# Stacked graph attention, convolution and relation layers with expert feed-forward blocks

A Trainium2 kernel in raw Bass, and a series of changes to it. Each change is traced through the code, then its result is given.

The sync engine streams weight chunks into `w_in`; ScalarE rounds each into `w_hi`, VectorE (tiles 0 to 2) and GPSIMD (tiles 3 to 5) put the remainder in `w_lo`, and the tensor engine multiplies the parts as three products in `mm3`. The counts of `w_full`, `w_high`, `w_low` and `w_used` carry a chunk from load to last use. Each attention layer runs eight heads (`up`, `spread`, `turn`, `attend`, `down`) and one last pass; `scores` on VectorE and `attend` on ScalarE build the softmax that `turn` transposes through `bank[7]`. Beside each head, one batch of edges goes through `batch_keys` and `batch_rows`, and GPSIMD adds its rows into the DRAM `table`. Counting semaphores with computed targets order everything.

## The inputs

The reference program's inputs, by name, type and shape:

~~~text
x: float32 [256, 768]
src: int32 [8192]
dst: int32 [8192]
edge_type_34: int32 [8192]
L0_gnn_W1: float32 [768, 6144]
L0_gnn_a_src1: float32 [8, 768]
L0_gnn_a_dst1: float32 [8, 768]
L0_gnn_b1: float32 [6144]
L0_gnn_W2: float32 [6144, 768]
L0_gnn_a_src2: float32 [1, 768]
L0_gnn_a_dst2: float32 [1, 768]
L0_gnn_b2: float32 [768]
L0_ffn_fc1_w: float32 [96, 768]
L0_ffn_fc1_b: float32 [96]
L0_ffn_fc2_w: float32 [768, 96]
L0_ffn_fc2_b: float32 [768]
L0_ffn_gate_pair: float32 [6, 2, 768]
L0_ffn_atom_in_w: float32 [5, 96, 768]
L0_ffn_atom_in_b: float32 [5, 96]
L0_ffn_atom_out_w: float32 [5, 768, 96]
L0_ffn_atom_out_b: float32 [5, 768]
L0_ffn_balance_bias: float32 [6, 2]
L1_gnn_W1: float32 [768, 6144]
L1_gnn_a_src1: float32 [8, 768]
L1_gnn_a_dst1: float32 [8, 768]
L1_gnn_b1: float32 [6144]
L1_gnn_W2: float32 [6144, 768]
L1_gnn_a_src2: float32 [1, 768]
L1_gnn_a_dst2: float32 [1, 768]
L1_gnn_b2: float32 [768]
L1_ffn_W1: float32 [512, 768]
L1_ffn_b1: float32 [512]
L1_ffn_W2: float32 [768, 512]
L1_ffn_b2: float32 [768]
L1_ffn_Wo: float32 [768, 768]
L1_ffn_bo: float32 [768]
L1_ffn_gamma: float32 [768]
L1_ffn_beta: float32 [768]
L2_gnn_W: float32 [768, 768]
L2_gnn_b: float32 [768]
L2_ffn_router_w: float32 [768, 8]
L2_ffn_router_b: float32 [8]
L2_ffn_w1: float32 [8, 768, 64]
L2_ffn_w2: float32 [8, 768, 64]
L2_ffn_w3: float32 [8, 64, 768]
L3_gnn_W_rel: float32 [34, 768, 768]
L3_gnn_W_root: float32 [768, 768]
L3_gnn_b_rgcn: float32 [768]
L3_gnn_W_gcn: float32 [768, 768]
L3_gnn_b_gcn: float32 [768]
L3_ffn_Wr: float32 [768, 8]
L3_ffn_br: float32 [8]
L3_ffn_W1: float32 [8, 768, 96]
L3_ffn_b1: float32 [8, 96]
L3_ffn_W2: float32 [8, 96, 768]
L3_ffn_b2: float32 [8, 768]
L3_ffn_ln_g: float32 [768]
L3_ffn_ln_b: float32 [768]
~~~

## The kernel

This version passes the check below. Parts that the changes do not touch are left out, as marked.

~~~python
from contextlib import ExitStack, contextmanager
import numpy as np
import concourse.bass as bass
from concourse import mybir
FP32 = mybir.dt.float32
BF16 = mybir.dt.bfloat16
FP32R = mybir.dt.float32r
INT32 = mybir.dt.int32
UINT32 = mybir.dt.uint32
ALU = mybir.AluOpType
ACT = mybir.ActivationFunctionType
AX = mybir.AxisListType
P = 128
N = 256
M = N // P
D = 768
K = D // P
E = 8192
ET = E // P
G = 4
RING = 3
HEADS = 8
REL = 34
HALF = D // 2
NONE = -1.0e30
LN_EPS = 1e-5
DUMP = REL * N
ROWS = DUMP + 2 * N
NCLS, ATOMS, FH = 6, 5, 96
INNER = 512
EXP2, HID2 = 8, 64
EXP3, HID3 = 8, 96
class Steps:
    def __init__(self, eng, sem):
        self.eng, self.sem, self.base, self.n = eng, sem, 0, 0
    def __call__(self, ins):
        ins.then_inc(self.sem, 1)
        self.n += 1
        self.eng.wait_ge(self.sem, self.base + self.n)
    @contextmanager
    def loop(self, first, last, each):
        before = self.n
        with self.eng.Fori(first, last) as i:
            self.base, self.n = (i - first) * each + before, 0
            yield i
            assert self.n == each, self.n
        self.base, self.n = 0, before + (last - first) * each
def gnn_ffn_kernel(nc, t):
    ctx = ExitStack()
    with ctx:
        def sb(name, shape, dt=FP32):
            return ctx.enter_context(nc.sbuf_tensor(name, shape, dt))
        def sem(name):
            return ctx.enter_context(nc.semaphore(name))
# ... lines 55 to 130 left out
        def batches(buf):
            return buf[:, 0:RING * G * N // 2].bitcast(BF16).rearrange("p (a g n) -> p a g n", a=RING, g=G)
        all_src, all_dst = batches(spare), batches(a_bc[:, :, :].rearrange("p a n -> p (a n)"))
        hrow = prob[0:FH + 1, 0, :]
        bank = [ctx.enter_context(nc.psum_tensor(f"bank{i}", [P, 512], FP32)) for i in range(8)]
        table = nc.dram_tensor("table", (ROWS, N), FP32, kind="Internal").ap()
# ... lines 137 to 169 left out
        def nth(c):
            return c - 1 if c < C_GAT[1] else c - 3
        NTH_GAT = (0, 18)
        SHAPES = {C_FFN0: (P, (3, 3), (ATOMS + 1) * FH), C_FFN0 + 1: (FH + 1, (3, 3), D), C_FFN1: (P, (3, 3), INNER),
                  C_FFN1 + 1: (P, (3, 1), D), C_FFN2: (P, (3, 3), INNER), C_FFN2 + 1: (P, (3, 3), INNER),
                  C_FFN2 + 2: (P, (3, 1), D), C_FFN3 + 1: (HID3 + 1, (3, 3), D), C_FFN3 + 2: (HID3 + 1, (1, 1), D)}
        WHOLE = (P, (3, 3), D)
        def used(c):
            return c + 3
        NCONST = 7
        LD_MID = {1: 16 * 3, 2: 16 * 6, 3: 16 * 11}
        def row_tiles(dram, n):
            return dram.rearrange("(k p) n -> p k n", p=n)
        def flat(ap):
            return ap.rearrange("p a b -> p (a b)")
        NODE_BANKS = [[(3, 0, 512, 0), (5, 0, 256, 512)], [(6, 0, 512, 0), (7, 0, 256, 512)]]
        SUM_BANKS = [[(0, 0, 512, 0), (2, 0, 256, 512)], [(1, 0, 512, 0), (2, 256, 512, 512)]]
        HT3 = [[flat(ap[0:HID3 + 1, 2 * j:2 * j + 2, :]) for ap in (hid_hi, hid_lo)] for j in range(3)] + \
              [[ap[0:HID3 + 1, 0, 0:512] for ap in (h_hi, h_lo)]]
        ZT = [flat(ap[0:FH + 1, 2:6, :])[:, 0:ATOMS * P] for ap in (hid_hi, hid_lo)]
        REL_A = [alpha, prob]
        REL_T = [(hid_hi, hid_lo), (xT_hi, xT_lo)]
        block = ctx.enter_context(nc.Block())
        @block.sync
        def _(sp):
# ... lines 195 to 197 left out
            def load(n, dram, shape=WHOLE):
                rows_, tiles, cols = shape
                for p in range(2):
                    sp.wait_ge(w_high[p], n)
                    sp.wait_ge(w_low[p], n)
                    sp.dma_start(w_in[0:rows_, p, 0:tiles[p], 0:cols],
                                 row_tiles(dram, rows_)[:, p * tiles[0]:p * tiles[0] + tiles[p], :]).then_inc(w_full[p], 16)
            def load_chunk(c, dram):
                load(nth(c), dram, SHAPES.get(c, WHOLE))
            def gat(layer):
                w1, w2, n0 = t[f"L{layer}_gnn_W1"], t[f"L{layer}_gnn_W2"], NTH_GAT[layer]
                load(n0 + 1, w1[:, 0:D])
                if layer == 0:
                    sp.wait_ge(zeroed, 1)
                    sp.dma_start(table.rearrange("(p t) n -> p t n", p=P),
                                 zrow[:, :].unsqueeze(1).to_broadcast([P, ROWS // P, N])).then_inc(cleared, 16)
                with sp.Fori(0, HEADS - 1) as h:
                    load(h * 2 + (n0 + 2), w1[:, bass.ds((h + 1) * D, D)])
                    load(h * 2 + (n0 + 3), w2[bass.ds(h * D, D), :])
                load(n0 + 2 * HEADS, w2[(HEADS - 1) * D:HEADS * D, :])
# ... lines 218 to 240 left out
        def _(pool):
# ... lines 242 to 245 left out
            pool.memset(hat[:, :], 1.0).then_inc(w_used, 2)
            pool.memset(first[:, :], 0.0).then_inc(b_taken, 1)
            for p in range(2):
                pool.memset(small[:, p:p + 1], 0.0).then_inc(w_high[p], 1)
                pool.memset(small[:, 2 + p:3 + p], 0.0).then_inc(w_low[p], 1)
            step(pool.memset(ident[:, :], 0.0))
            step(pool.memset(tril[:, :], 1.0))
# ... lines 253 to 256 left out
            pool.iota(iota[:, :], pattern=[[1, N]], base=0, channel_multiplier=0,
                      allow_small_or_imprecise_dtypes=True).then_inc(consts, 1)
            pool.iota(pcol[:, :], pattern=[[0, 1]], base=DUMP, channel_multiplier=1,
                      allow_small_or_imprecise_dtypes=True).then_inc(consts, 1)
            pool.iota(iota8[:, :], pattern=[[1, 8]], base=-8, channel_multiplier=0,
                      allow_small_or_imprecise_dtypes=True).then_inc(consts, 1)
            def low(n, half, shape=WHOLE):
                rows_, tiles, cols = shape
                pool.wait_ge(w_high[1], n + 1)
                pool.tensor_tensor(w_lo[0:rows_, half, 3:3 + tiles[1], 0:cols], w_in[0:rows_, 1, 0:tiles[1], 0:cols],
                                   w_hi[0:rows_, half, 3:3 + tiles[1], 0:cols].bitcast(FP32), ALU.subtract).then_inc(w_low[1], 1)
            def low_chunk(c):
                low(nth(c), c % 2, SHAPES.get(c, WHOLE))
            def index(b):
                pool.wait_ge(e_added, b * (16 * G) + 16)
                pool.wait_ge(b_first, b + 1)
                step(pool.tensor_tensor(row_f[:, :], spill[:, bass.ds(b * G, G)], first[:, :], ALU.mult))
                step(pool.tensor_tensor(row_f[:, :], row_f[:, :], key[:, bass.ds(b * G, G)], ALU.add))
                pool.sem_inc(b_turn, 1)
                step(pool.tensor_copy(row_i[:, :], row_f[:, :]))
                pool.sem_inc(b_taken, 1)
            def add(b, g):
                pool.wait_ge(b_kept, b * 2 + (g // 2 + 1))
                pool.wait_ge(e_added, b * (16 * G) + (16 * g + 16))
                pool.sem_inc(b_turn, 1)
                pool.indirect_dma_start(
                    out=table, out_offset=bass.IndirectOffsetOnAxis(ap=row_i[:, g:g + 1], axis=0),
                    in_=rows[:, g, :], in_offset=None, compute_op=ALU.add).then_inc(e_added, 16)
            def batch(b):
                index(b)
                for g in range(G):
                    add(b, g)
            def gat(layer):
                c0, n0, b0 = C_GAT[layer], NTH_GAT[layer], layer * HEADS
                def head(h):
                    low(h * 2 + (n0 + 2), 0)
                    batch(h + (b0 - 1))
                    low(h * 2 + (n0 + 3), 1)
                for half in range(2):
                    low(n0 + 2 + half, half)
                with step.loop(1, HEADS - 1, 3) as h:
                    head(h)
                low(n0 + 2 * HEADS, 1)
                low_chunk(c0 + 18)
                batch(HEADS - 2 + b0)
                low_chunk(c0 + 19)
                batch(HEADS - 1 + b0)
            low(1, 0)
            pool.wait_ge(consts, NCONST)
            step(pool.tensor_copy(dump_i[:, :], pcol[:, :]))
            pool.wait_ge(cleared, 16)
            pool.indirect_dma_start(
                out=table, out_offset=bass.IndirectOffsetOnAxis(ap=dump_i[:, :], axis=0),
                in_=zrow[:, :], in_offset=None, compute_op=ALU.add).then_inc(e_added, 16)
            gat(0)
            low(NTH_GAT[1] + 1, 0)
            gat(1)
            for c in range(C_FFN1 + 2, C_REL):
                low_chunk(c)
            with pool.Fori(0, REL // 2) as i:
                for half in range(2):
                    low(i * 2 + (nth(C_REL) + half), half)
            for c in range(C_GCN3, C_FFN3 + 3):
                low_chunk(c)
        @block.tensor
        def _(pe):
            def mm(out, lhsT, rhs, start=True, stop=True, **kw):
                return pe.matmul(out, lhsT, rhs, start=start, stop=stop, **kw)
            def mm3(outs, lhsT, start, stop, **kw):
                for a in range(2):
                    for out, rhs in outs:
                        for b in range(2 - a):
                            last = mm(out, lhsT[a], rhs[b], start and a + b == 0, stop and a == 1, **kw)
                return last
            def part(hi, lo, *idx):
                return hi[idx], lo[idx]
            def weights(n):
                for p in range(2):
                    pe.wait_ge(w_low[p], n + 1)
            def chunk(c):
                weights(nth(c))
            def seed(banks):
                for b in banks:
                    last = mm(bank[b][:, :], zero[:, 0:P], zero[:, :], True, False, skip_group_check=True)
                return last
            def transposed(i):
                for m in range(M):
                    pe.wait_ge(ln_xn, 2 * i + m + 1)
                    for j in range(3):
                        for k in (2 * j, 2 * j + 1):
                            last = pe.transpose(bank[3 + j][:, (k % 2) * N + m * P:(k % 2) * N + (m + 1) * P],
                                                xn[:, m, k * P:(k + 1) * P], ident[:, :])
                        if m == M - 1:
                            last.then_inc(ln_t, 1)
                pe.wait_ge(ln_low, 3 * i + 3)
            def nodes(m, banks, lhs, rhs):
                n = len(lhs)
                for k in range(n):
                    last = mm3([(bank[b][:, c0:c1], rhs(k, o, o + c1 - c0)) for (b, c0, c1, o) in banks[m]],
                               lhs[k], k == 0, k == n - 1)
                return last
            def add(m, lhs, rhs, end=False):
                n = len(lhs)
                for k in range(n):
                    last = mm3([(bank[b][:, c0:c1], rhs(k, o, o + c1 - c0)) for (b, c0, c1, o) in SUM_BANKS[m]],
                               lhs[k], False, end and k == n - 1, skip_group_check=True)
                return last
            def node_tile(hi, lo, m, ks):
                return [(hi[:, k, m * P:(m + 1) * P], lo[:, k, m * P:(m + 1) * P]) for k in range(ks)]
            def of_w(half, rows_=P):
                return lambda k, c0, c1: (w_hi[0:rows_, half, k, c0:c1], w_lo[0:rows_, half, k, c0:c1])
            def of_h(sm, c0, c1):
                return h_hi[:, sm, c0:c1], h_lo[:, sm, c0:c1]
            def batch_keys(b):
                pe.wait_ge(b_hot, b + 1)
                for g in range(G):
                    last = mm(bank[7][:, g * P:(g + 1) * P], ones[:, :], kdiag[:, g, :])
                last.then_inc(b_key, 1)
            def batch_rows(b, j, to=7):
                pe.wait_ge(b_same, b + 1)
                if j == 1 and to == 7:
                    pe.wait_ge(b_kept, b * 2 + 1)
                for g in range(2):
                    last = mm(bank[to][:, g * N:(g + 1) * N], same[:, 2 * j + g, :], osrc[:, 2 * j + g, :])
                last.then_inc(b_rows, 1)
            def spread(u):
                pe.wait_ge(scored, u + 1)
                for m in range(M):
                    last = mm(bank[7][:, m * P:(m + 1) * P], scal[:, m:m + 1].to_broadcast([P, P]), ident[:, :])
                last.then_inc(src_row, 1)
            def turn(u):
                pe.wait_ge(normed, u + 1)
                for sm in range(M):
                    for m in range(M):
                        last = pe.transpose(bank[7][:, sm * N + m * P:sm * N + (m + 1) * P], alpha[:, m, sm * P:(sm + 1) * P], ident[:, :])
                last.then_inc(aT_mm, 1)
            def parts_kept(u):
                pe.wait_ge(aT_low, u + 1)
                pe.wait_ge(h_low, u + 1)
            def gat(layer, between=lambda: None):
                c0, n0, b0 = C_GAT[layer], NTH_GAT[layer], layer * HEADS
                def up(h, n, first=False):
                    for m, banks in ((0, (5, 6)), (1, (3, 4))):
                        if not first:
                            pe.wait_ge(z_kept, (h + HEADS * layer) * 3 + (-2 if m == 0 else 0))
                        if m == 1:
                            between() if first else batch_rows(h + (b0 - 1), 0)
                        for k in range(K):
                            if m == 0 and k % 3 == 0:
                                pe.wait_ge(w_low[k // 3], n + 1)
                            last = mm3([(bank[banks[j]][:, 0:HALF], part(w_hi, w_lo, slice(0, P), 0, k, slice(j * HALF, (j + 1) * HALF)))
                                        for j in range(2)],
                                       part(xT_hi, xT_lo, slice(0, P), k, slice(m * P, (m + 1) * P)), k == 0, k == K - 1)
                        last.then_inc(*((h_mm, 1) if m == 0 else (w_used, 2 if first else 1)))
                    if not first:
                        batch_rows(h + (b0 - 1), 1)
                def down(h, n, i0, i1, last_head=False):
                    for i in range(i0, i1):
                        m, k = i // K, i % K
                        if m == 0 and k % 2 == 0:
                            pe.wait_ge(hid_low, (h + HEADS * layer) * 3 + (k // 2 + 1))
                        if m == 0 and k % 3 == 0:
                            pe.wait_ge(w_low[k // 3], n + 1)
                        last = mm3([(bank[b][:, c0_:c1], of_w(1)(k, o, o + c1 - c0_)) for (b, c0_, c1, o) in SUM_BANKS[m]],
                                   part(hid_hi, hid_lo, slice(0, P), k, slice(m * P, (m + 1) * P)), False,
                                   last_head and k == K - 1, skip_group_check=True)
                    if i1 == M * K:
                        last.then_inc(w_used, 2 if last_head else 1)
                def attend(h):
                    for j, b in enumerate((5, 3, 4)):
                        for k in (2 * j, 2 * j + 1):
                            for sm in range(M):
                                last = mm3([(bank[b][:, (k % 2) * N:(k % 2 + 1) * N], part(aT_hi, aT_lo, slice(0, P), sm))],
                                           of_h(sm, k * P, (k + 1) * P), sm == 0, sm == M - 1)
                        last.then_inc(att_mm, 1)
                up(0, n0 + 1, True)
                pe.wait_ge(*((e_mask, 1) if layer == 0 else (b_kept, 2 * b0)))
                seed((0, 1, 2))
                spread(9 * layer)
                turn(9 * layer)
                parts_kept(9 * layer)
                attend(0)
                with pe.Fori(1, HEADS) as h:
                    batch_keys(h + (b0 - 1))
                    up(h, h * 2 + n0)
                    down(h - 1, h * 2 + (n0 + 1), 0, 3)
                    pe.wait_ge(b_kept, h * 2 + 2 * b0)
                    spread(h + 9 * layer)
                    down(h - 1, h * 2 + (n0 + 1), 3, 11)
                    turn(h + 9 * layer)
                    down(h - 1, h * 2 + (n0 + 1), 11, M * K)
                    parts_kept(h + 9 * layer)
                    attend(h)
                batch_keys(HEADS - 1 + b0)
                down(HEADS - 1, n0 + 2 * HEADS, 0, M * K, True)
                pe.wait_ge(b_same, HEADS + b0)
                spread(HEADS + 9 * layer)
                pe.wait_ge(h_high, (HEADS + 9 * layer) * 4 + 4)
                for j in range(2):
                    batch_rows(HEADS - 1 + b0, j, to=j)
                turn(HEADS + 9 * layer)
                parts_kept(HEADS + 9 * layer)
                for m in range(M):
                    nodes(m, NODE_BANKS, [part(aT_hi, aT_lo, slice(0, P), sm, slice(m * P, (m + 1) * P)) for sm in range(M)],
                          of_h).then_inc(att2_mm, 1)
            pe.wait_ge(consts, NCONST)
            seed((0,)).then_inc(e_used, RING)
            transposed(0)
            def count():
                def count_batch(b, a):
                    pe.wait_ge(e_hot, b + 1)
                    for g in range(G):
                        for m in range(M):
                            last = mm(bank[0][:, m * N:(m + 1) * N], all_dst[:, a, g, m * P:(m + 1) * P], all_src[:, a, g, :],
                                      False, False, skip_group_check=True)
                    last.then_inc(e_used, 1)
                with pe.Fori(0, ET // G // RING) as i:
                    for a in range(RING):
                        count_batch(i * RING + a, a)
                for a in range(ET // G % RING):
                    count_batch(ET // G // RING * RING + a, a)
                mm(bank[0][:, :], zero[:, 0:P], zero[:, :], False, True, skip_group_check=True).then_inc(e_cnt, 1)
            gat(0, count)
            transposed(1)
# ... lines 481 to 500 left out
            def columns(count, half, hi, lo, ks, first_bank, marks):
                for c in range(count):
                    for k in range(ks):
                        last = mm3([(bank[first_bank + c // 2][:, (c % 2) * N:(c % 2 + 1) * N], part(hi, lo, slice(0, P), k))],
                                   of_w(half)(k, c * P, (c + 1) * P), k == 0, k == ks - 1)
                    if c % 2:
                        last.then_inc(marks[c // 2], 1)
# ... lines 508 to 530 left out
            def router(s):
                pe.wait_ge(rw_low, s - 1)
                for m in range(M):
                    for k in range(K):
                        last = mm3([(bank[6][:, m * 8:(m + 1) * 8], part(rw_hi, rw_lo, slice(0, P), slice(k * 8, (k + 1) * 8)))],
                                   part(xT_hi, xT_lo, slice(0, P), k, slice(m * P, (m + 1) * P)), k == 0, k == K - 1)
                last.then_inc(f_mm[s], 1)
# ... lines 538 to 564 left out
            def turn_rel(r, half):
                pe.wait_ge(r_norm, r + 1)
                for sm in range(M):
                    for m in range(M):
                        last = pe.transpose(bank[7][:, sm * N + m * P:sm * N + (m + 1) * P], REL_A[half][:, m, sm * P:(sm + 1) * P], ident[:, :])
                last.then_inc(r_t, 1)
            def mean(r):
                pe.wait_ge(r_tlow, r + 1)
                for j in range(3):
# ... lines 574 to 577 left out
                    last.then_inc(r_mm, 1)
            def relation(r, half, ahead=True, end=False):
                if ahead:
                    turn_rel(r + 1, 1 - half)
# ... lines 582 to 618 left out
        def _(act):
# ... lines 620 to 626 left out
            def row_bc(out, dram, mark):
                act.dma_start(out, dram.partition_broadcast(P)).then_inc(mark, 16)
            def load_heads(layer, h):
                for j, a in enumerate(("a_src1", "a_dst1")):
                    row_bc(a_bc[:, j, :], t[f"L{layer}_gnn_{a}"][bass.ds(h, 1), :].rearrange("a n -> (a n)"), ld_a)
            def load_last(layer):
                for j, a in enumerate(("a_src2", "a_dst2")):
                    row_bc(a_bc[:, j, :], t[f"L{layer}_gnn_{a}"][0, :], ld_a)
            def keep(out, ps, mark, func=ACT.Copy, **kw):
                act.activation(out, ps, func, **kw).then_inc(mark, 1)
            def high(n, free, half, shape=WHOLE):
                rows_, tiles, cols = shape
                act.wait_ge(w_used, free)
                for p in range(2):
                    act.wait_ge(w_full[p], n * 16)
                    keep(w_hi[0:rows_, half, 3 * p:3 * p + tiles[p], 0:cols], w_in[0:rows_, p, 0:tiles[p], 0:cols], w_high[p])
            def high_chunk(c):
                high(nth(c), used(c - 2), c % 2, SHAPES.get(c, WHOLE))
            deviations = [0]
            def deviation(*tiles):
                for m in tiles:
                    deviations[0] += 1
                    act.wait_ge(ln_var, deviations[0])
                    keep(std[:, m:m + 1], mv[:, m, 1:2], ln_std, ACT.Sqrt, bias=LN_EPS)
            def transposed(i):
                for j in range(3):
                    act.wait_ge(ln_t, 3 * i + j + 1)
                    keep(flat(xT_hi[:, 2 * j:2 * j + 2, :]), bank[3 + j][:, :], ln_high)
            def attend(u, ahead):
                act.wait_ge(masked, u + 1)
                for m in range(M):
                    keep(prob[:, m, :], score[:, m, :], exped, ACT.Exp, bias=small[:, m:m + 1])
                ahead()
                act.wait_ge(aT_mm, u + 1)
                keep(flat(aT_hi[:, :, :]), bank[7][:, :], aT_high)
            def batch_rows(b, j, at=7):
                if j == 0:
                    act.wait_ge(e_added, b * (16 * G) + 16)
                act.wait_ge(b_rows, b * 2 + (j + 1))
                keep(flat(rows[:, 2 * j:2 * j + 2, :]), bank[at][:, :], b_kept)
            def gat(layer, after):
                c0, n0, b0 = C_GAT[layer], NTH_GAT[layer], layer * HEADS
                def head(h, ahead, first_head=False, last_head=False):
                    u = h + 9 * layer
                    for m, banks in ((0, (5, 6)), (1, (3, 4))):
                        if m == 0:
                            act.wait_ge(h_mm, h + (HEADS * layer + 1))
                        else:
                            act.wait_ge(w_used, h * 2 + used(c0))
                        for out, mark in ((h_sb, h_kept), (h_hi, h_high)):
                            for j in range(2):
                                keep(out[:, m, j * HALF:(j + 1) * HALF], bank[banks[j]][:, 0:HALF], mark)
                        if not first_head:
                            batch_rows(h + (b0 - 1), m)
                    if not last_head:
                        high(h * 2 + (n0 + 2), h * 2 + (c0 + 3), 0)
                    attend(u, ahead)
                    n2 = n0 + 2 * HEADS if last_head else h * 2 + (n0 + 3)
                    if last_head:
                        high(n2, h * 2 + (c0 + 4), 1)
                    a = (h + HEADS * layer) * 3
                    for j, b in enumerate((5, 3, 4)):
                        act.wait_ge(att_mm, a + (j + 1))
                        for k in (2 * j, 2 * j + 1):
                            last = act.activation(z_b[:, k, :], bank[b][:, (k % 2) * N:(k % 2 + 1) * N], ACT.Identity,
                                                  bias=b1_head[:, k:k + 1])
                        last.then_inc(z_kept, 1)
                    for j in range(3):
                        act.wait_ge(z_neg, a + (j + 1))
                        keep(neg_b[:, 2 * j:2 * j + 2, :], neg_b[:, 2 * j:2 * j + 2, :], z_exp, ACT.Exp)
                    if not last_head:
                        high(n2, h * 2 + (c0 + 4), 1)
                    for j in range(3):
                        act.wait_ge(elu, a + (j + 1))
                        keep(hid_hi[:, 2 * j:2 * j + 2, :], neg_b[:, 2 * j:2 * j + 2, :], hid_high)
                head(0, lambda: load_heads(layer, 1), first_head=True)
                with act.Fori(1, HEADS - 1) as h:
                    head(h, lambda: load_heads(layer, h + 1))
                head(HEADS - 1, lambda: load_last(layer), last_head=True)
                high(nth(c0 + 18), c0 + 17, 0, SHAPES.get(c0 + 18, WHOLE))
                act.wait_ge(w_used, used(c0 + 17))
                for out, mark in ((h_sb, h_kept), (h_hi, h_high)):
                    for m in range(M):
                        for (b, c0_, c1, o) in SUM_BANKS[m]:
                            keep(out[:, m, o:o + c1 - c0_], bank[b][:, c0_:c1], mark)
                attend(HEADS + 9 * layer, after)
                high_chunk(c0 + 19)
            deviation(0, 1)
            transposed(0)
            high(1, 1, 0)
            act.wait_ge(ld_const, 16 * 6)
            act.wait_ge(e_cnt, 1)
            load_heads(0, 0)
            gat(0, lambda: load_heads(1, 0))
            act.dma_start(gp[:, :, :], t["L0_ffn_gate_pair"]).then_inc(ld_gate, 16)
            deviation(0, 1)
            transposed(1)
            for j in range(2):
                batch_rows(HEADS * 1 - 1, j, at=j)
            row_bc(bias_bc[:, :], t["L1_gnn_b2"], ld_bias)
            act.wait_ge(f_dve[0], 1)
            keep(gate[:, 8:11], gate[:, 0:3], f_act[0], ACT.Sqrt)
            act.wait_ge(f_dve[0], 2)
            keep(gate[:, 24:26], gate[:, 22:24], f_act[0], ACT.Exp)
            act.wait_ge(f_mm[0], 1)
            keep(hrow[0:FH, :], bank[3][0:FH, 0:N], f_act[0], ACT.Gelu, bias=sbias[0:FH, 0:1])
            act.wait_ge(w_used, used(C_FFN0))
            for a in range(ATOMS):
                keep(hat[0:FH, a * NCLS:(a + 1) * NCLS], bank[4][0:FH, a * NCLS:(a + 1) * NCLS], f_act[0], ACT.Gelu,
                     bias=sbias[0:FH, a + 1:a + 2])
            act.wait_ge(f_dve[0], 4)
            keep(hid_hi[0:FH + 1, 0, :], hrow, f_act[0])
            act.wait_ge(f_dve[0], 6)
            keep(ZT[0], zt, f_act[0])
            high(NTH_GAT[1] + 1, used(C_GAT[1] - 2), 0)
            deviation(0, 1)
            transposed(2)
            gat(1, lambda: None)
            deviation(0, 1)
            transposed(3)
            for j in range(2):
                batch_rows(HEADS * 2 - 1, j, at=j)
            row_bc(hbias_bc[:, :], t["L1_ffn_bo"], ld_mid)
            row_bc(gamma_bc[:, :], t["L1_ffn_gamma"], ld_mid)
            row_bc(beta_bc[:, :], t["L1_ffn_beta"], ld_mid)
            row_bc(bias_bc[:, :], t["L2_gnn_b"], ld_bias)
            for c in range(INNER // P):
                act.wait_ge(*((f_mm[1], 1) if c < 2 else (w_used, used(C_FFN1))))
                for out in (z_b, hid_hi):
                    keep(out[:, c, :], bank[3 + c // 2][:, (c % 2) * N:(c % 2 + 1) * N], f_act[1], ACT.Relu,
                         bias=sbias[:, 6 + c:7 + c])
            high_chunk(C_FFN1 + 2)
            act.wait_ge(e_cntT, 1)
            keep(flat(cntT_hi[:, :, :]), bank[1][:, :], e_cntT_high)
            act.wait_ge(e_deg, 1)
            keep(sd[:, :], deg[:, :], e_std, ACT.Sqrt)
            for c in range(K):
                act.wait_ge(*((f_mm[1], 2 + c // 2) if c < 4 else (w_used, used(C_FFN1 + 1))))
                for out in (neg_b, xT_hi):
                    keep(out[:, c, :], bank[5 + c // 2][:, (c % 2) * N:(c % 2 + 1) * N], f_act[1], ACT.Identity,
# ... lines 767 to 770 left out
            def gcn(s, c):
                act.wait_ge(e_dinv, 1)
                for m in range(M):
                    act.wait_ge(*((g_mm, s + 1) if m == 0 else (w_used, used(c))))
                    for out, mark in ((h_sb, g_kept), (h_hi, g_high)):
                        for (b, c0, c1, o) in NODE_BANKS[m]:
                            keep(out[:, m, o:o + c1 - c0], bank[b][:, c0:c1], mark, scale=dinv[:, m:m + 1])
# ... lines 778 to 798 left out
            for m in range(M):
                act.wait_ge(*((f_mm[2], 4) if m == 0 else (w_used, used(C_FFN2 + 2))))
                for (b, c0, c1, o) in NODE_BANKS[m]:
                    keep(outb[:, m, o:o + c1 - c0], bank[b][:, c0:c1], f_act[2])
# ... lines 803 to 806 left out
            def load_counts(r, half):
                act.dma_start(ct[:, half, :, :], table[bass.ds(r * N, N), :].rearrange("(m p) n -> p m n", p=P))\
                   .then_inc(ld_ct[half], 16)
# ... lines 810 to 844 left out
        def _(dve):
            step = Steps(dve, dve_step)
            add_, mul, mx = ALU.add, ALU.mult, ALU.max
            def tt(out, a, b, op):
                return dve.tensor_tensor(out, a, b, op)
            def ts(out, a, s1, op0, s2=None, op1=None):
                return dve.tensor_scalar(out, a, s1, s2, op0, op1) if op1 is not None else dve.tensor_scalar(out, a, s1, None, op0)
            def dot(out, a, b, acc, op0=mul, op1=add_):
                return dve.tensor_tensor_reduce(out=out, in0=a, in1=b, scale=1.0, scalar=0.0, op0=op0, op1=op1, accum_out=acc)
            def low_of(out, whole, high_, mark):
                tt(out, whole, high_.bitcast(FP32), ALU.subtract).then_inc(mark, 1)
            def low(n, half, shape=WHOLE):
                rows_, tiles, cols = shape
                dve.wait_ge(w_high[0], n + 1)
                low_of(w_lo[0:rows_, half, 0:tiles[0], 0:cols], w_in[0:rows_, 0, 0:tiles[0], 0:cols],
                       w_hi[0:rows_, half, 0:tiles[0], 0:cols], w_low[0])
            def low_chunk(c):
                low(nth(c), c % 2, SHAPES.get(c, WHOLE))
            moments_taken = [0]
# ... lines 864 to 871 left out
            def normalise(m):
                moments(x_sb, m)
                ts(xn[:, m, :], x_sb[:, m, :], mv[:, m, 0:1], ALU.subtract, rstd[:, m:m + 1], mul).then_inc(ln_xn, 1)
            def transposed(i):
                for j in range(3):
                    dve.wait_ge(ln_high, 3 * i + j + 1)
                    low_of(flat(xT_lo[:, 2 * j:2 * j + 2, :]), bank[3 + j][:, :], flat(xT_hi[:, 2 * j:2 * j + 2, :]), ln_low)
            def turned(i, bias=None):
                dve.wait_ge(ln_xn, 2 * i + 2)
                transposed(i)
                if bias is not None:
                    dve.wait_ge(ld_bias, 16 * (bias + 1))
                    for m in range(M):
                        last = tt(x_sb[:, m, :], x_sb[:, m, :], bias_bc[:, :], add_)
                    step(last)
            def scores(u, layer, ahead):
                dve.wait_ge(ld_a, u * 32 + 32)
                for j, m in ((0, 0), (1, 0), (0, 1), (1, 1)):
                    dve.wait_ge(h_kept, u * 4 + (2 * m + 2))
                    last = dot(junk[:, :], h_sb[:, m, :], a_bc[:, j, :], scal[:, 2 * j + m:2 * j + m + 1])
                    if (j, m) == (0, 1):
                        last.then_inc(scored, 1)
                        dve.wait_ge(scored, u + 1)
                    else:
                        step(last)
                dve.wait_ge(h_high, u * 4 + 4)
                low_of(h_lo[:, :, :], h_sb[:, :, :], h_hi[:, :, :], h_low)
                dve.wait_ge(src_row, u + 1)
                for m in range(M):
                    last = ts(score[:, m, :], bank[7][:, 0:N], scal[:, 2 + m:3 + m], add_)
                step(last)
                step(dve.scalar_tensor_tensor(flat(leaky[:, :, :]), flat(score[:, :, :]), 0.2, flat(score[:, :, :]), mul, mx))
                step(tt(flat(score[:, :, :]), flat(leaky[:, :, :]), flat(mask[:, :, :]), add_))
                dve.tensor_reduce(small[:, 0:M], score[:, :, :], AX.X, mx, negate=True).then_inc(masked, 1)
                ahead()
                for m in range(M):
                    dve.wait_ge(exped, u * 2 + m + 1)
                    last = dot(leaky[:, m, :], prob[:, m, :], cnt[:, layer, m, :], small[:, 2 + m:3 + m])
                step(last)
                if layer == 1:
                    step(ts(small[:, 2:4], small[:, 2:4], 1e-16, add_))
                step(dve.reciprocal(small[:, 4:6], small[:, 2:4]))
                for m in range(M):
                    last = ts(alpha[:, m, :], leaky[:, m, :], small[:, 4 + m:5 + m], mul)
                last.then_inc(normed, 1)
                dve.wait_ge(aT_high, u + 1)
                low_of(flat(aT_lo[:, :, :]), bank[7][:, :], flat(aT_hi[:, :, :]), aT_low)
            def batch_firsts(b):
                dve.wait_ge(b_key, b + 1)
                for g in range(G):
                    last = dve.tensor_scalar(same[:, g, :], bank[7][:, g * P:(g + 1) * P], key[:, bass.ds(b * G + g, 1)], None, ALU.is_equal)
                last.then_inc(b_same, 1)
                dve.wait_ge(b_same, b + 1)
                tt(kdiag[:, :, :], same[:, :, :], tril[:, :].unsqueeze(1).to_broadcast([P, G, P]), mul).then_inc(b_tri, 1)
                dve.wait_ge(b_tri, b + 1)
                dve.wait_ge(b_taken, b + 1)
                dve.tensor_reduce(first[:, :], kdiag[:, :, :], AX.X, mx).then_inc(b_first, 1)
            def gat(layer):
                c0, n0 = C_GAT[layer], NTH_GAT[layer]
                step(ts(flat(mask[:, :, :]), flat(cnt[:, layer, :, :]), 0.0, ALU.is_equal, NONE, mul))
                def head(h, first_head=False, last_head=False):
                    b = h + HEADS * layer
                    step(dve.tensor_copy(b1_head[:, :], b1c[:, layer, bass.ds(h * K, K)]))
                    scores(h + 9 * layer, layer, lambda: None if first_head or last_head else low(h * 2 + (n0 + 2), 0))
                    if first_head:
                        low(n0 + 2, 0)
                    for g in range(G):
                        dve.tensor_scalar(osrc[:, g, :], iota[:, :], edge_f[:, 0, bass.ds(b * G + g, 1)], None, ALU.is_equal)
                        last = dve.tensor_scalar(kdiag[:, g, :], ident[:, :], key[:, bass.ds(b * G + g, 1)], None, mul)
                    last.then_inc(b_hot, 1)
                    if last_head:
                        low(n0 + 2 * HEADS, 1)
                    a = (h + HEADS * layer) * 3
                    for j in range(3):
                        dve.wait_ge(z_kept, a + (j + 1))
                        ts(flat(neg_b[:, 2 * j:2 * j + 2, :]), flat(z_b[:, 2 * j:2 * j + 2, :]), 0.0, ALU.min).then_inc(z_neg, 1)
                    for j in range(3):
                        dve.wait_ge(z_exp, a + (j + 1))
                        dve.scalar_tensor_tensor(flat(neg_b[:, 2 * j:2 * j + 2, :]), flat(neg_b[:, 2 * j:2 * j + 2, :]), -1.0,
                                                 flat(z_b[:, 2 * j:2 * j + 2, :]), add_, mx).then_inc(elu, 1)
                    if not last_head:
                        batch_firsts(b)
                    for j in range(3):
                        dve.wait_ge(hid_high, a + (j + 1))
                        low_of(hid_lo[:, 2 * j:2 * j + 2, :], neg_b[:, 2 * j:2 * j + 2, :], hid_hi[:, 2 * j:2 * j + 2, :], hid_low)
                    if last_head:
                        batch_firsts(b)
                    else:
                        low(h * 2 + (n0 + 3), 1)
                head(0, first_head=True)
                with step.loop(1, HEADS - 1, 9 + layer) as h:
                    head(h)
                head(HEADS - 1, last_head=True)
                low_chunk(c0 + 18)
                scores(HEADS + 9 * layer, layer, lambda: None)
                low_chunk(c0 + 19)
                for m in range(M):
                    dve.wait_ge(att2_mm, 2 * layer + m + 1)
                    step(to_stream(m))
                    normalise(m)
            def to_stream(m):
                for (b, c0, c1, o) in NODE_BANKS[m]:
                    last = tt(x_sb[:, m, o:o + c1 - c0], x_sb[:, m, o:o + c1 - c0], bank[b][:, c0:c1], add_)
                return last
            dve.wait_ge(consts, NCONST)
            dve.wait_ge(ld_x, 16)
            for m in range(M):
                normalise(m)
            turned(0, bias=0)
            low(1, 0)
# ... lines 982 to 985 left out
            def one_hot(b, a):
                dve.wait_ge(e_used, b + 1)
                for g in range(G):
                    for j, out in ((0, all_src), (1, all_dst)):
                        last = dve.tensor_scalar(out[:, a, g, :], iota[:, :], edge_f[:, j, bass.ds(b * G + g, 1)], None, ALU.is_equal)
                last.then_inc(e_hot, 1)
            with dve.Fori(0, ET // G // RING) as i:
# ... lines 993 to 1059 left out
            def plus_beta():
                for m in range(M):
                    last = tt(x_sb[:, m, :], x_sb[:, m, :], beta_bc[:, :], add_)
                step(last)
# ... lines 1064 to 1089 left out
            for m in range(M):
                dve.wait_ge(*((f_mm[1], 4) if m == 0 else (w_used, used(C_FFN1 + 2))))
                step(affine_out(m, True))
                normalise(m)
            def gcn_low(s):
                for m in range(M):
                    dve.wait_ge(g_kept, 4 * s + 2 * m + 2)
                    dve.wait_ge(g_high, 4 * s + 2 * m + 2)
                    low_of(h_lo[:, m, :], h_sb[:, m, :], h_hi[:, m, :], g_low)
                dve.wait_ge(rw_high, s + 1)
                low_of(rw_lo[:, :], rw[:, :], rw_hi[:, :], rw_low)
# ... lines 1101 to 1114 left out
            def bc(ap):
                return ap.to_broadcast([P, M, 8])
            i8 = iota8[:, :].unsqueeze(1).to_broadcast([P, M, 8])
            def first_max(p, o):
                step(dve.tensor_reduce(lg[:, o, :, 0], lg[:, p, :, :], AX.X, mx))
                step(tt(lg[:, o + 1, :, :], lg[:, p, :, :], bc(lg[:, o, :, 0:1]), ALU.is_equal))
                step(tt(lg[:, o + 1, :, :], lg[:, o + 1, :, :], i8, mul))
                step(dve.tensor_reduce(lg[:, o + 2, :, 0], lg[:, o + 1, :, :], AX.X, ALU.min))
                step(tt(lg[:, o + 3, :, :], i8, bc(lg[:, o + 2, :, 0:1]), ALU.is_equal))
# ... lines 1124 to 1199 left out
            for m in range(M):
                dve.wait_ge(*((f_mm[3], 2) if m == 0 else (w_used, used(C_FFN3))))
                for (b, c0, c1, o) in NODE_BANKS[m]:
                    last = tt(h_sb[:, m, o:o + c1 - c0], bank[b][:, c0:c1], hbias_bc[:, o:o + c1 - c0], add_)
# ... lines 1204 to 1215 left out
            for m in range(M):
                dve.wait_ge(w_used, used(C_FFN3 + 1 + m))
                affine_out(m, False).then_inc(out_ready, 1)
                dve.wait_ge(out_ready, m + 1)
def kernel(**inputs):
# ... lines 1221 to 1224 left out
    def put(name, v):
        arrays[name] = np.ascontiguousarray(v)
# ... lines 1227 to 1255 left out
    for name, v in arrays.items():
        t[name] = nc.dram_tensor(name, v.shape, mybir.dt.from_np(v.dtype), kind="ExternalInput").ap()
    t["out"] = nc.dram_tensor("out", (N, D), FP32, kind="ExternalOutput").ap()
# ... lines 1259 to 1262 left out
~~~

## The check

Each version is built for the chip and then run in the instruction-level simulator with its race detector on. The run must end, and the outputs must be finite and agree with the reference within bounds. A version can fail by a data race (a PSUM bank conflict among them), a semaphore race, a deadlock, NaN or inf, wrong values, a read of memory that it has not written, or a refusal by the build. The simulator fills memory that was never written with NaN and refuses most reads of bytes that still belong to an earlier tile.

## Change 1, to the kernel above

~~~diff
--- before.py
+++ after.py
@@ -287,7 +287,7 @@
                 for g in range(G):
                     add(b, g)
             def gat(layer):
-                c0, n0, b0 = C_GAT[layer], NTH_GAT[layer], layer * HEADS
+                n0, b0 = NTH_GAT[layer], layer * HEADS
                 def head(h):
                     low(h * 2 + (n0 + 2), 0)
                     batch(h + (b0 - 1))
@@ -297,9 +297,7 @@
                 with step.loop(1, HEADS - 1, 3) as h:
                     head(h)
                 low(n0 + 2 * HEADS, 1)
-                low_chunk(c0 + 18)
                 batch(HEADS - 2 + b0)
-                low_chunk(c0 + 19)
                 batch(HEADS - 1 + b0)
             low(1, 0)
             pool.wait_ge(consts, NCONST)
~~~

The change removes GPSIMD's `low_chunk(c0 + 18)` and `low_chunk(c0 + 19)` from its `gat`, together with the local `c0` they used. Two things are to be checked: whether `w_low[1]` still reaches every count that `load` on the sync engine and `weights` on the tensor engine wait for, and whether tiles 3 to 5 of `w_lo` hold those two chunks' low parts before they are read.

`w_low[1]` starts at 1 from a GPSIMD memset and rises once per GPSIMD `low`. Through `gat(0)` the remaining calls cover chunk 1, chunks 2 and 3, chunks 4 to 15 in the loop, and chunk 16, so the count stands at 17. `gat(1)` opens with chunk `NTH_GAT[1] + 1` = 19, so `c0 + 18` and `c0 + 19` are chunks 17 and 18. A `load` of chunk 17 needs 17 and goes. A `load` of chunk 18 needs 18 and parks at `p` = 1.

ScalarE's `high_chunk(c0 + 19)` therefore parks on `w_full[1]` at 18 * 16 = 288. GPSIMD parks in `add(7, 0)` on `b_kept` at 15: heads 1 to 7 gave 14, and the next raise is `batch_rows(HEADS * 1 - 1, j, at=j)`, behind that `high_chunk`. GPSIMD's next `low` lies behind `batch(7)`. Sync waits for GPSIMD, GPSIMD for ScalarE, ScalarE for sync.

Tiles 3 to 5 of `w_lo` still hold chunk 14 in half 0 and chunk 16 in half 1. That fault is never reached, because `weights(17)` also needs `w_low[1]` at 18.

Verdict: it deadlocks.

Result: the version deadlocked.

~~~text
DeadlockException: Deadlock detected!
simulate(): machine quiescent with 39 timeline(s) still parked — deadlock:
  core 0 I-1243: parked on DeviceAcquire { device: Engine { engine: PE, component: WAIT_STAGE }, role: OTHER, parts: DeviceParts { mask: 65535, mode: 0 } }
  core 0 I-1243: parked on SemWait { wait: SyncWait { sync_type: semaphore, id: 145, ant_name: Some("ln_xn"), wait_mode: sem_ge_imm, wait_value: Some(3), wait_reg: None }, receive_overhead_ns: 29 }
  core 0 I-1244: parked on DeviceAcquire { device: Engine { engine: PE, component: WAIT_STAGE }, role: OTHER, parts: DeviceParts { mask: 65535, mode: 0 } }
  core 0 I-1245: parked on DeviceAcquire { device: Engine { engine: PE, component: WAIT_STAGE }, role: OTHER, parts: DeviceParts { mask: 65535, mode: 0 } }
[cut]
~~~

## Change 2, to the kernel above

~~~diff
--- before.py
+++ after.py
@@ -744,8 +744,6 @@
             gat(1, lambda: None)
             deviation(0, 1)
             transposed(3)
-            for j in range(2):
-                batch_rows(HEADS * 2 - 1, j, at=j)
             row_bc(hbias_bc[:, :], t["L1_ffn_bo"], ld_mid)
             row_bc(gamma_bc[:, :], t["L1_ffn_gamma"], ld_mid)
             row_bc(beta_bc[:, :], t["L1_ffn_beta"], ld_mid)
@@ -962,8 +960,7 @@
                 with step.loop(1, HEADS - 1, 9 + layer) as h:
                     head(h)
                 head(HEADS - 1, last_head=True)
-                low_chunk(c0 + 18)
-                scores(HEADS + 9 * layer, layer, lambda: None)
+                scores(HEADS + 9 * layer, layer, lambda: low_chunk(c0 + 18))
                 low_chunk(c0 + 19)
                 for m in range(M):
                     dve.wait_ge(att2_mm, 2 * layer + m + 1)
~~~

The change removes ScalarE's two `batch_rows(HEADS * 2 - 1, j, at=j)` calls after `gat(1)` and moves VectorE's `low_chunk(c0 + 18)` into the last `scores` call as its `ahead`. Two things are to be checked: whether the moved `low_chunk` waits on nothing that itself waits for its `w_low[0]`, and whether `rows` and `b_kept` still receive what GPSIMD's `add` needs for the last batch.

The moved `low_chunk` waits for `w_high[0]`, which ScalarE raises in `high(nth(c0 + 18), c0 + 17, 0, ...)`. That call stands before the `h_kept` and `h_high` keeps of the last pass, and `scores` awaits those keeps before it reaches `ahead()`. `masked` is raised before `ahead()` too, so ScalarE's exponentials can run. `load` of the next chunk needs this `w_low[0]`, but ScalarE uses that chunk only in `high_chunk(c0 + 19)`, after `attend`. The move closes no circle.

`b_kept` is raised in ScalarE's `batch_rows`, twice per batch. Heads 1 to 7 of layer 0 give 14, `batch_rows(HEADS * 1 - 1, j, at=j)` gives 16, and heads 1 to 7 of layer 1 give 30. The removed calls were batch 15. GPSIMD's `add(15, 0)` waits for 15 * 2 + 1 = 31, and `rows` still holds batch 14.

GPSIMD parks there, before `for c in range(C_FFN1 + 2, C_REL)`. Its 36 `low` calls leave `w_low[1]` at 37, so a `load` of chunk 38, which needs 38, parks as well, and `weights(37)` could not pass either. ScalarE has no call left that could release `b_kept`, and the kernel deadlocks.

Verdict: it deadlocks.

Result: the version deadlocked.

~~~text
DeadlockException: Deadlock detected!
simulate(): machine quiescent with 33 timeline(s) still parked — deadlock:
  core 0 I-2024: parked on DeviceAcquire { device: Engine { engine: PE, component: WAIT_STAGE }, role: OTHER, parts: DeviceParts { mask: 65535, mode: 0 } }
  core 0 I-2024: parked on SemWait { wait: SyncWait { sync_type: semaphore, id: 132, ant_name: Some("b_kept"), wait_mode: sem_ge_imm, wait_value: Some(32), wait_reg: None }, receive_overhead_ns: 29 }
  core 0 I-2025: parked on DeviceAcquire { device: Engine { engine: PE, component: WAIT_STAGE }, role: OTHER, parts: DeviceParts { mask: 65535, mode: 0 } }
  core 0 I-2026: parked on DeviceAcquire { device: Engine { engine: PE, component: WAIT_STAGE }, role: OTHER, parts: DeviceParts { mask: 65535, mode: 0 } }
[cut]
~~~

## Change 3, to the kernel above

~~~diff
--- before.py
+++ after.py
@@ -392,7 +392,7 @@
                 last.then_inc(aT_mm, 1)
             def parts_kept(u):
                 pe.wait_ge(aT_low, u + 1)
-                pe.wait_ge(h_low, u + 1)
+                pe.wait_ge(h_low, u * 2 + 2)
             def gat(layer, between=lambda: None):
                 c0, n0, b0 = C_GAT[layer], NTH_GAT[layer], layer * HEADS
                 def up(h, n, first=False):
@@ -718,6 +718,7 @@
             act.wait_ge(e_cnt, 1)
             load_heads(0, 0)
             gat(0, lambda: load_heads(1, 0))
+            act.wait_ge(h_low, 2 * (HEADS + 1))
             act.dma_start(gp[:, :, :], t["L0_ffn_gate_pair"]).then_inc(ld_gate, 16)
             deviation(0, 1)
             transposed(1)
@@ -884,9 +885,14 @@
                     for m in range(M):
                         last = tt(x_sb[:, m, :], x_sb[:, m, :], bias_bc[:, :], add_)
                     step(last)
-            def scores(u, layer, ahead):
+            def scores(u, layer, ahead, together=False):
                 dve.wait_ge(ld_a, u * 32 + 32)
-                for j, m in ((0, 0), (1, 0), (0, 1), (1, 1)):
+                def h_parts(m):
+                    dve.wait_ge(h_high, u * 4 + (2 * m + 2))
+                    low_of(h_lo[:, m, :], h_sb[:, m, :], h_hi[:, m, :], h_low)
+                for j, m in ((0, 0), (0, 1), (1, 0), (1, 1)) if together else ((0, 0), (1, 0), (0, 1), (1, 1)):
+                    if not together and (j, m) == (0, 1):
+                        h_parts(0)
                     dve.wait_ge(h_kept, u * 4 + (2 * m + 2))
                     last = dot(junk[:, :], h_sb[:, m, :], a_bc[:, j, :], scal[:, 2 * j + m:2 * j + m + 1])
                     if (j, m) == (0, 1):
@@ -894,8 +900,6 @@
                         dve.wait_ge(scored, u + 1)
                     else:
                         step(last)
-                dve.wait_ge(h_high, u * 4 + 4)
-                low_of(h_lo[:, :, :], h_sb[:, :, :], h_hi[:, :, :], h_low)
                 dve.wait_ge(src_row, u + 1)
                 for m in range(M):
                     last = ts(score[:, m, :], bank[7][:, 0:N], scal[:, 2 + m:3 + m], add_)
@@ -903,6 +907,8 @@
                 step(dve.scalar_tensor_tensor(flat(leaky[:, :, :]), flat(score[:, :, :]), 0.2, flat(score[:, :, :]), mul, mx))
                 step(tt(flat(score[:, :, :]), flat(leaky[:, :, :]), flat(mask[:, :, :]), add_))
                 dve.tensor_reduce(small[:, 0:M], score[:, :, :], AX.X, mx, negate=True).then_inc(masked, 1)
+                if together:
+                    h_parts(0)
                 ahead()
                 for m in range(M):
                     dve.wait_ge(exped, u * 2 + m + 1)
@@ -914,6 +920,7 @@
                 for m in range(M):
                     last = ts(alpha[:, m, :], leaky[:, m, :], small[:, 4 + m:5 + m], mul)
                 last.then_inc(normed, 1)
+                h_parts(1)
                 dve.wait_ge(aT_high, u + 1)
                 low_of(flat(aT_lo[:, :, :]), bank[7][:, :], flat(aT_hi[:, :, :]), aT_low)
             def batch_firsts(b):
@@ -963,7 +970,7 @@
                     head(h)
                 head(HEADS - 1, last_head=True)
                 low_chunk(c0 + 18)
-                scores(HEADS + 9 * layer, layer, lambda: None)
+                scores(HEADS + 9 * layer, layer, lambda: None, together=True)
                 low_chunk(c0 + 19)
                 for m in range(M):
                     dve.wait_ge(att2_mm, 2 * layer + m + 1)
~~~

The change computes `h_lo` one tile at a time at new places in `scores`, reorders the dots of the last pass, doubles the `h_low` counts, and adds a ScalarE wait before the `gp` load. Two things are to be checked: whether `h_low` at `u * 2 + 2` covers both tiles in every pass, and whether every overwrite of `h_sb` and `h_hi` follows the later `h_parts(1)`.

`h_parts(m)` raises `h_low` once, and each pass calls it for both tiles: tile 0 before dot (0, 1), or after `masked` when `together`, and tile 1 after `normed`. Pass `u` starts from 2u and ends at 2u + 2, the count `parts_kept(u)` awaits. ScalarE raises `h_high` twice per tile, tile 0 first, so `u * 4 + (2 * m + 2)` covers tile `m`; the dots have already awaited the same `h_kept` count. In the new dot order `scored` still follows (0, 0) and (0, 1), the two columns `spread` reads.

Inside the heads, ScalarE awaits `att_mm` before the next head's keeps. `attend` raises it only behind `parts_kept(u)`, so `h_parts(1)` is done. After pass 8 the added wait for 18 = 2 * 9 holds the `gp` DMA and everything later on ScalarE. After pass 17, `transposed(3)` waits on `ln_t`, which rests on `ln_xn` from `normalise`, itself behind `att2_mm` and that pass's `parts_kept`.

Rewriting `h_lo` tile 0 is safe too: its `h_high` follows `h_mm`, or in a last pass `w_used`, raised by matmuls issued after the previous pass's reads, and the Trainium skill (TensorE: Matmul & The Clock Gate) states that matmuls complete in program order.

Verdict: it passes the check.

Result: the version passed the check.

## Change 4, on top of change 3

~~~diff
--- before.py
+++ after.py
@@ -907,8 +907,6 @@
                 step(dve.scalar_tensor_tensor(flat(leaky[:, :, :]), flat(score[:, :, :]), 0.2, flat(score[:, :, :]), mul, mx))
                 step(tt(flat(score[:, :, :]), flat(leaky[:, :, :]), flat(mask[:, :, :]), add_))
                 dve.tensor_reduce(small[:, 0:M], score[:, :, :], AX.X, mx, negate=True).then_inc(masked, 1)
-                if together:
-                    h_parts(0)
                 ahead()
                 for m in range(M):
                     dve.wait_ge(exped, u * 2 + m + 1)
@@ -920,7 +918,6 @@
                 for m in range(M):
                     last = ts(alpha[:, m, :], leaky[:, m, :], small[:, 4 + m:5 + m], mul)
                 last.then_inc(normed, 1)
-                h_parts(1)
                 dve.wait_ge(aT_high, u + 1)
                 low_of(flat(aT_lo[:, :, :]), bank[7][:, :], flat(aT_hi[:, :, :]), aT_low)
             def batch_firsts(b):
@@ -969,8 +966,7 @@
                 with step.loop(1, HEADS - 1, 9 + layer) as h:
                     head(h)
                 head(HEADS - 1, last_head=True)
-                low_chunk(c0 + 18)
-                scores(HEADS + 9 * layer, layer, lambda: None, together=True)
+                scores(HEADS + 9 * layer, layer, lambda: low_chunk(c0 + 18))
                 low_chunk(c0 + 19)
                 for m in range(M):
                     dve.wait_ge(att2_mm, 2 * layer + m + 1)
~~~

The change removes the calls `h_parts(1)` and, for `together`, `h_parts(0)` from the later part of `scores`, and passes `low_chunk(c0 + 18)` as `ahead` of the last pass, without `together`. Two things are to be checked: whether `w_high[0]` can reach the count `low_chunk` awaits at its new place, and whether both tiles of `h_lo` are written and `h_low` reaches `u * 2 + 2`.

The moved `low_chunk(c0 + 18)` waits for `w_high[0]`. ScalarE raises it in `high(nth(c0 + 18), c0 + 17, 0, ...)`, ahead of the last pass's keeps into `h_sb`, and `scores` awaits those keeps through `h_kept` before `ahead()`. The count is reachable there, and this place holds.

`h_parts(0)` is now called once per pass, before dot (0, 1), and `h_parts(1)` is called nowhere. Each pass raises `h_low` by one, while `parts_kept(u)` still awaits `u * 2 + 2`. In pass 0 of layer 0 the tensor engine needs 2 and finds 1.

It parks before `attend(0)`, so `att_mm` stays 0 and ScalarE parks on `att_mm` at 1 before its first `z_b` writes. `z_kept` stays 0, and VectorE, past its `low(n0 + 2, 0)` and one-hots, parks on `z_kept` at 1. The next raise of `h_low` lies in `scores(1, ...)`, behind that wait. Tensor engine, ScalarE and VectorE wait in a circle. Tile 1 of `h_lo` is also never written, but `attend(0)` reads it only after the blocked wait, so the deadlock comes first.

Verdict: it deadlocks.

Result: the version deadlocked.

~~~text
DeadlockException: Deadlock detected!
simulate(): machine quiescent with 61 timeline(s) still parked — deadlock:
  core 0 I-320: parked on SemWait { wait: SyncWait { sync_type: semaphore, id: 103, ant_name: Some("w_high_1"), wait_mode: sem_ge_imm, wait_value: Some(4), wait_reg: None }, receive_overhead_ns: 35 }
  core 0 I-322: parked on DeviceAcquire { device: Engine { engine: Pool, component: WAIT_STAGE }, role: OTHER, parts: DeviceParts { mask: 65535, mode: 0 } }
  core 0 I-3486: parked on SemWait { wait: SyncWait { sync_type: semaphore, id: 163, ant_name: Some("att_mm"), wait_mode: sem_ge_imm, wait_value: Some(1), wait_reg: None }, receive_overhead_ns: 8 }
  core 0 I-3487: parked on DeviceAcquire { device: Engine { engine: Activation, component: WAIT_STAGE }, role: OTHER, parts: DeviceParts { mask: 65535, mode: 0 } }
[cut]
~~~

## Change 5, on top of change 3

~~~diff
--- before.py
+++ after.py
@@ -442,9 +442,9 @@
                     down(h - 1, h * 2 + (n0 + 1), 0, 3)
                     pe.wait_ge(b_kept, h * 2 + 2 * b0)
                     spread(h + 9 * layer)
-                    down(h - 1, h * 2 + (n0 + 1), 3, 11)
+                    down(h - 1, h * 2 + (n0 + 1), 3, 10)
                     turn(h + 9 * layer)
-                    down(h - 1, h * 2 + (n0 + 1), 11, M * K)
+                    down(h - 1, h * 2 + (n0 + 1), 10, M * K)
                     parts_kept(h + 9 * layer)
                     attend(h)
                 batch_keys(HEADS - 1 + b0)
~~~

The change moves `turn` in the tensor engine's head loop one step earlier among the `down` steps, from after step 10 to after step 9. Two things are to be checked: whether the two `down` calls around it still cover every remaining step once and raise `w_used` once, and whether `turn` writes `bank[7]` only after its last readers, with `normed` reachable without the moved step.

The three `down` calls in the loop now take steps 0 to 2, 3 to 9 and 10 to 11, and `M * K` is 12, so every step runs once and in the same order. Only the call whose `i1` equals 12 raises `w_used`, as one increment. Step 10 is `m` = 1, `k` = 4: it has no wait of its own, and writes banks 1 and 2 through `SUM_BANKS[1]`, apart from the `bank[7]` that `turn` writes.

Ahead of `turn`, `bank[7]` is read last by ScalarE's `batch_rows`, finished at the `b_kept` wait before `spread`, and by VectorE's `score` adds. Those adds pass a `step` wait before `normed` is raised, and `turn` awaits `normed` at `u + 1`, so its transposes follow the last reader.

`normed` needs `ld_a`, `h_kept`, `h_high`, `src_row`, `exped` and, in `ahead`, `w_high[0]`. ScalarE's second tile and its `high(h * 2 + (n0 + 2), h * 2 + (c0 + 3), 0)` need `w_used` at the count that `up(h)` supplies. The increment of `down(h - 1)` is first needed by `high(n2, h * 2 + (c0 + 4), 1)`, which ScalarE issues after `attend`. No wait on the path to `normed` needs step 10.

Verdict: it passes the check.

Result: the version passed the check.
